# A change to a kernel

A Trainium2 kernel in Tile for eight cores. Each change is traced through the code before it is run; then its result is given, and at the end why.

## The inputs

From the reference program:

~~~python
kernel_name = 'mk_xattn_ffn_d1_seqx_r2_a79cbe'
~~~

The reference program's inputs, by name, type and shape, before any split over the cores:

~~~text
x: bfloat16 [16, 224, 512]
ctx_768: bfloat16 [16, 750, 384]
L0_xattn_Wq: bfloat16 [512, 512]
L0_xattn_bq: bfloat16 [512]
L0_xattn_Wk: bfloat16 [512, 384]
L0_xattn_bk: bfloat16 [512]
L0_xattn_Wv: bfloat16 [512, 384]
L0_xattn_bv: bfloat16 [512]
L0_xattn_Wo: bfloat16 [512, 512]
L0_xattn_bo: bfloat16 [512]
L0_ffn_w1: bfloat16 [8, 512, 256]
L0_ffn_b1: bfloat16 [8, 256]
L0_ffn_w2: bfloat16 [8, 256, 512]
L0_ffn_b2: bfloat16 [8, 512]
L0_ffn_centroids: bfloat16 [8, 512]
L0_ffn_w_route: bfloat16 [8, 512]
~~~

## The kernel

This version passes the check below.

~~~python
import math
from concourse import mybir
from concourse.libnrt import PhysicalAddress, get_dma_mask_from_physical, logical_to_physical_core_id
from concourse.masks import make_identity
F32 = mybir.dt.float32
BF = mybir.dt.bfloat16
AF = mybir.ActivationFunctionType
ALU = mybir.AluOpType
CORES = 8
NB = 2
T = 224
TP = 112
D = 512
C = 384
KV = 750
JT = 125
NJ = 6
H = 16
E = 8
SCALE = 1.0 / (32.0 ** 0.5)
EPS = 1e-5
def input_shard_spec():
    s = ("core_a", "core_b", "hbm")
    return {"x": (s, None, None), "ctx_768": (s, None, None)}
def kernel(tc, ins, outs):
    nc = tc.nc
    ins = {k: v[tuple(slice(None) for _ in v.shape)] for k, v in ins.items()}
    out = outs[0][:, :, :]
    x, ctx = ins["x"], ins["ctx_768"]
    Wq, Wk, Wv, Wo = (ins["L0_xattn_W" + c] for c in "qkvo")
    bq, bk, bv, bo = (ins["L0_xattn_b" + c] for c in "qkvo")
    w1, b1, w2, b2 = (ins["L0_ffn_" + c] for c in ("w1", "b1", "w2", "b2"))
    cent, wroute = ins["L0_ffn_centroids"], ins["L0_ffn_w_route"]
    from contextlib import ExitStack
    with ExitStack() as es:
        cp = es.enter_context(tc.sbuf_pool(name="const", bufs=1))
        wk2 = es.enter_context(tc.sbuf_pool(name="work", bufs=2))
        pp = es.enter_context(tc.sbuf_pool(name="probs", bufs=4))
        ps_s = es.enter_context(tc.psum_pool(name="ps_s", bufs=2))
        ps_o = es.enter_context(tc.psum_pool(name="ps_o", bufs=1))
        ps_g = es.enter_context(tc.psum_pool(name="ps_g", bufs=3))
        def gen(shape, dt=F32):
            return ps_g.tile(shape, dt, name="gen", tag="gen")
        xt = [cp.tile([TP, 2, D], BF, name=f"x{b}") for b in range(NB)]
        small = cp.tile([28, 128], BF, name="small")
        rt = cp.tile([2 * E, D], BF, name="rt")
        bo_b = cp.tile([TP, D], BF, name="bo_b")
        b2p = cp.tile([128, D], BF, name="b2p")
        w1s = cp.tile([128, 4, E, 256], BF, name="w1s")
        w2s = cp.tile([128, 16, D], BF, name="w2s")
        WqT = cp.tile([128, 4, D], BF, name="WqT")
        WkT = cp.tile([128, 3, D], BF, name="WkT")
        WvT = cp.tile([128, 3, D], BF, name="WvT")
        WoT = cp.tile([128, 4, D], BF, name="WoT")
        ctxT = [cp.tile([128, 3, 752], BF, name=f"ctxT{b}") for b in range(NB)]
        ctx_f = ctx.rearrange("b s c -> (b s) c")
        off = [0, 2]
        nc.scalar.dma_start(out=xt[0][:], in_=x[0].rearrange("(t p) d -> p t d", p=TP))
        nc.sync.dma_start_transpose(out=WkT[:], in_=Wk)
        nc.sync.dma_start_transpose(out=ctxT[0][:], in_=ctx_f[0:752, :])
        nc.sync.dma_start_transpose(out=WqT[:], in_=Wq)
        nc.sync.dma_start_transpose(out=WvT[:], in_=Wv)
        nc.scalar.dma_start(out=small[0:4, :], in_=bq.rearrange("(m p) -> m p", p=128))
        nc.scalar.dma_start(out=small[4:8, :], in_=bk.rearrange("(m p) -> m p", p=128))
        nc.scalar.dma_start(out=small[8:12, :], in_=bv.rearrange("(m p) -> m p", p=128))
        nc.scalar.dma_start(out=small[12:28, :], in_=b1.rearrange("e (h p) -> (e h) p", p=128))
        nc.sync.dma_start_transpose(out=ctxT[1][:], in_=ctx_f[748:1500, :])
        nc.sync.dma_start_transpose(out=WoT[:], in_=Wo)
        ident = cp.tile([128, 128], BF, name="ident")
        make_identity(nc, ident[:])
        mhalf = cp.tile([128, 1], F32, name="mhalf")
        nc.gpsimd.memset(mhalf[:], -0.5)
        econst = cp.tile([128, E], F32, name="econst")
        nc.gpsimd.memset(econst[:], math.e)
        Vaug = [cp.tile([JT, NJ, H, 33], BF, name=f"V{b}") for b in range(NB)]
        for b in range(NB):
            nc.gpsimd.memset(Vaug[b][:, :, :, 32:33], 1.0)
        attnT = [cp.tile([128, 4, T], BF, name=f"attnT{b}") for b in range(NB)]
        x1 = [cp.tile([TP, 2, D], F32, name=f"x1{b}") for b in range(NB)]
        x1nT = [cp.tile([128, 4, T], BF, name=f"x1nT{b}") for b in range(NB)]
        gp = [cp.tile([TP, 2, 128], BF, name=f"gp{b}") for b in range(NB)]
        gB = [cp.tile([128, E, T], BF, name=f"gB{b}") for b in range(NB)]
        gT = [cp.tile([128, T], BF, name=f"gT{b}") for b in range(NB)]
        pre = [cp.tile([128, 16, T], BF, name=f"pre{b}") for b in range(NB)]
        for b in range(NB):
            nc.gpsimd.memset(gp[b][:], 0.0)
        nc.gpsimd.memset(b2p[:], 0.0)
        def late_loads():
            nc.sync.dma_start(out=xt[1][:], in_=x[1].rearrange("(t p) d -> p t d", p=TP))
            nc.sync.dma_start(out=bo_b[:], in_=bo.rearrange("(o d) -> o d", o=1).to_broadcast([TP, D]))
            nc.sync.dma_start(out=rt[0:E, :], in_=cent)
            nc.sync.dma_start(out=rt[E:2 * E, :], in_=wroute)
            nc.sync.dma_start(out=b2p[0:E, :], in_=b2)
            for e in range(E):
                nc.sync.dma_start(out=w1s[:, :, e, :], in_=w1[e].rearrange("(k p) h -> p k h", p=128))
            for i in range(4):
                nc.sync.dma_start(out=w2s[:, 4 * i:4 * i + 4, :],
                                  in_=w2[2 * i:2 * i + 2].rearrange("e (h p) d -> p (e h) d", p=128))
        cols = cp.tile([128, 28], F32, name="cols")
        wr = cp.tile([128, 4, 16], BF, name="wr")
        def rsqrt(ap, n):
            nc.gpsimd.tensor_tensor(ap, ap, mhalf[:n, :], ALU.pow)
        def bias_cols():
            pt = gen([128, 28], BF)
            nc.tensor.transpose(pt[:], small[:], ident[:28, :28])
            nc.vector.tensor_copy(cols[:], pt[:])
        def route_weights():
            csq = cp.tile([E, D], F32, name="csq")
            cn = cp.tile([E, 1], F32, name="cn")
            nc.gpsimd.tensor_tensor(csq[:], rt[0:E, :], rt[0:E, :], ALU.mult)
            nc.vector.reduce_sum(cn[:], csq[:], axis=mybir.AxisListType.X)
            nc.vector.tensor_scalar(cn[:], cn[:], 1e-24, None, ALU.max)
            rsqrt(cn[:], E)
            nc.vector.tensor_scalar(rt[0:E, :], rt[0:E, :], cn[:], None, ALU.mult)
        def route_weights_T():
            pr = gen([128, 4, 16], BF)
            for k in range(4):
                nc.tensor.transpose(pr[:, k, :], rt[:, k * 128:(k + 1) * 128], ident[:16, :16])
            nc.vector.tensor_copy(wr[:], pr[:])
        def layernorm(src, dst, tag):
            st = wk2.tile([TP, 6], F32, name="st", tag="st" + tag)
            mv = wk2.tile([TP, 2], F32, name="mv", tag="mv" + tag)
            rs = wk2.tile([TP, 1], F32, name="rs", tag="rs" + tag)
            nc.vector.bn_stats(st[:], src)
            nc.vector.bn_aggr(mv[:], st[:])
            nc.vector.tensor_scalar(rs[:], mv[:, 1:2], EPS, None, ALU.add)
            rsqrt(rs[:], TP)
            nc.vector.tensor_scalar(dst, src, mv[:, 0:1], rs[:], ALU.subtract, ALU.mult)
            return mv, rs
        xb = [cp.tile([TP, 2, D], F32, name=f"xb{b}") for b in range(NB)]
        xnT = [cp.tile([128, 4, T], BF, name=f"xnT{b}") for b in range(NB)]
        QT = [cp.tile([128, 4, T], BF, name=f"QT{b}") for b in range(NB)]
        KT = [cp.tile([128, 4, KV], BF, name=f"KT{b}") for b in range(NB)]
        def transposes(src, n=4):
            p = gen([128, n, TP], BF)
            for k in range(n):
                nc.tensor.transpose(p[:, k, :], src[:, k * 128:(k + 1) * 128], ident[:TP, :TP])
            return p
        xn1 = [cp.tile([TP, 2, D], BF, name=f"xn1{b}") for b in range(NB)]
        def ln1_stats(b):
            for t in range(2):
                layernorm(xt[b][:, t, :], xn1[b][:, t, :], "1")
                nc.gpsimd.tensor_tensor(xb[b][:, t, :], xt[b][:, t, :], bo_b[:], ALU.add)
        def ln1_T(b, t):
            p = transposes(xn1[b][:, t, :])
            nc.vector.tensor_copy(xnT[b][:, :, t * TP:(t + 1) * TP], p[:])
        def qproj(b, m2):
            p = gen([128, 2, T])
            for i in range(2):
                m = m2 * 2 + i
                for k in range(4):
                    nc.tensor.matmul(p[:, i, :], lhsT=WqT[:, k, m * 128:(m + 1) * 128],
                                     rhs=xnT[b][:, k, :], start=(k == 0), stop=(k == 3))
            nc.vector.tensor_tensor(
                QT[b][:, m2 * 2:m2 * 2 + 2, :], p[:],
                cols[:, m2 * 2:m2 * 2 + 2].unsqueeze(2).to_broadcast([128, 2, T]), ALU.add)
        def kproj(b, g, h):
            p = gen([128, 375])
            for k in range(3):
                nc.tensor.matmul(p[:], lhsT=WkT[:, k, g * 128:(g + 1) * 128],
                                 rhs=ctxT[b][:, k, off[b] + h * 375:off[b] + (h + 1) * 375],
                                 start=(k == 0), stop=(k == 2))
            nc.vector.tensor_scalar(KT[b][:, g, h * 375:(h + 1) * 375], p[:],
                                    cols[:, 4 + g:5 + g], None, ALU.add)
        def vproj(b, j):
            p = gen([JT, D])
            for k in range(3):
                nc.tensor.matmul(p[:], lhsT=ctxT[b][:, k, off[b] + j * JT:off[b] + (j + 1) * JT],
                                 rhs=WvT[:, k, :], start=(k == 0), stop=(k == 2))
            nc.vector.tensor_copy(Vaug[b][:, j, :, 0:32], p[:].rearrange("p (h d) -> p h d", d=32))
        attn = [cp.tile([128, 2, D], BF, name=f"attn{b}") for b in range(NB)]
        def scores(b, g, r):
            pts = [ps_s.tile([JT, 2, 512], F32, name="s", tag="s") for _ in range(2)]
            for jj in range(2):
                j = r * 2 + jj
                for hh in range(4):
                    nc.tensor.matmul(pts[hh // 2][:, hh % 2, jj * T:(jj + 1) * T],
                                     lhsT=KT[b][32 * hh:32 * hh + 32, g, j * JT:(j + 1) * JT],
                                     rhs=QT[b][32 * hh:32 * hh + 32, g, :],
                                     start=True, stop=True)
            pbs = []
            for half in range(2):
                pb = pp.tile([JT, 2, 2, T], BF, name="pb", tag="pb")
                nc.scalar.activation(
                    pb[:], pts[half][:, :, 0:2 * T].rearrange("p h (j t) -> p h j t", t=T),
                    AF.Exp, scale=SCALE)
                pbs.append(pb)
            return pbs
        opool = {}
        def av(b, g, r, pbs):
            if r == 0:
                opool["o"] = ps_o.tile([128, 2, 4, 33], F32, name="o", tag="o")
            o = opool["o"]
            first = r == 0
            for half in range(2):
                for h2 in range(2):
                    hh = half * 2 + h2
                    for jj in range(2):
                        j = r * 2 + jj
                        for qt in range(2):
                            nc.tensor.matmul(o[:, qt, hh, :],
                                             lhsT=pbs[half][:, h2, jj, qt * 96:qt * 96 + 128],
                                             rhs=Vaug[b][:, j, g * 4 + hh, :],
                                             start=first, stop=(j == NJ - 1), skip_group_check=True)
                            first = False
            if r == 2:
                rc = wk2.tile([128, 2, 4], F32, name="rc", tag="rc")
                nc.vector.reciprocal(rc[:], o[:, :, :, 32])
                nc.vector.tensor_tensor(
                    attn[b][:, :, g * 128:(g + 1) * 128].rearrange("p q (h d) -> p q h d", d=32),
                    o[:, :, :, 0:32], rc[:].unsqueeze(3).to_broadcast([128, 2, 4, 32]), ALU.mult)
        def attn_T(b, g):
            p = gen([128, 2, 128], BF)
            for qt in range(2):
                nc.tensor.transpose(p[:, qt, :], attn[b][:, qt, g * 128:(g + 1) * 128], ident[:])
            nc.vector.tensor_scalar(attnT[b][:, g, 0:128], p[:, 0, :], cols[:, 8 + g:9 + g], None, ALU.add)
            nc.vector.tensor_scalar(attnT[b][:, g, 128:T], p[:, 1, 32:128], cols[:, 8 + g:9 + g], None, ALU.add)
        ln2 = {}
        def wo(b, t):
            p = gen([TP, D])
            for g in range(4):
                nc.tensor.matmul(p[:], lhsT=attnT[b][:, g, t * TP:(t + 1) * TP], rhs=WoT[:, g, :],
                                 start=(g == 0), stop=(g == 3))
            nc.vector.tensor_tensor(x1[b][:, t, :], p[:], xb[b][:, t, :], ALU.add)
            xn = wk2.tile([TP, D], BF, name="x1n", tag="x1n")
            ln2[b, t] = (xn, *layernorm(x1[b][:, t, :], xn[:], "2"))
        def x1n_T(b, t):
            p = transposes(ln2[b, t][0])
            nc.vector.tensor_copy(x1nT[b][:, :, t * TP:(t + 1) * TP], p[:])
        def logits(b, t):
            _, mv, rs = ln2[b, t]
            pl = gen([TP, 16])
            for k in range(4):
                nc.tensor.matmul(pl[:], lhsT=x1nT[b][:, k, t * TP:(t + 1) * TP], rhs=wr[:, k, :],
                                 start=(k == 0), stop=(k == 3))
            lg = wk2.tile([TP, 16], F32, name="lg", tag="lg")
            nc.vector.tensor_copy(lg[:], pl[:])
            inv = wk2.tile([TP, 1], F32, name="inv", tag="inv")
            nc.vector.tensor_tensor(inv[:], rs[:], rs[:], ALU.mult)
            nc.vector.tensor_scalar(inv[:], inv[:], mv[:, 1:2], float(D), ALU.mult, ALU.mult)
            nc.vector.tensor_scalar(inv[:], inv[:], 1e-24, None, ALU.max)
            rsqrt(inv[:], TP)
            l8 = wk2.tile([TP, E], F32, name="l8", tag="l8")
            nc.vector.scalar_tensor_tensor(l8[:], lg[:, 0:E], inv[:], lg[:, E:16], ALU.mult, ALU.add)
            m8 = wk2.tile([TP, E], F32, name="m8", tag="m8")
            nc.vector.max(m8[:], l8[:])
            lm = wk2.tile([TP, E], F32, name="lm", tag="lm")
            nc.vector.tensor_scalar(lm[:], l8[:], m8[:, 0:1], None, ALU.subtract)
            ex = wk2.tile([TP, E], F32, name="ex", tag="ex")
            nc.gpsimd.tensor_tensor(ex[:], econst[:TP, :], lm[:], ALU.pow)
            gm = wk2.tile([TP, E], F32, name="gm", tag="gm")
            sm = wk2.tile([TP, 1], F32, name="sm", tag="sm")
            nc.vector.scalar_tensor_tensor(gm[:], l8[:], m8[:, 1:2], ex[:], ALU.is_ge, ALU.mult, accum_out=sm[:])
            nc.vector.reciprocal(sm[:], sm[:])
            nc.vector.tensor_scalar(gp[b][:, t, 0:E], gm[:], sm[:], None, ALU.mult)
        def gates_T(b, t):
            p = gen([128, TP], BF)
            nc.tensor.transpose(p[:], gp[b][:, t, :], ident[:TP, :TP])
            nc.vector.tensor_copy(gT[b][:, t * TP:(t + 1) * TP], p[:])
        def gates_B(b, t):
            for e4 in range(2):
                p = gen([128, 4, TP])
                for e in range(4):
                    c = e4 * 4 + e
                    nc.tensor.matmul(p[:, e, :], lhsT=gp[b][:, t, c:c + 1].to_broadcast([TP, 128]),
                                     rhs=ident[:TP, :TP], start=True, stop=True)
                nc.vector.tensor_copy(gB[b][:, e4 * 4:e4 * 4 + 4, t * TP:(t + 1) * TP], p[:])
        def w1mm(b, e):
            p = gen([128, 2, T])
            for h in range(2):
                for k in range(4):
                    nc.tensor.matmul(p[:, h, :], lhsT=w1s[:, k, e, h * 128:(h + 1) * 128], rhs=x1nT[b][:, k, :],
                                     start=(k == 0), stop=(k == 3))
            return p
        def gate_mul(b, e):
            nc.vector.tensor_tensor(pre[b][:, 2 * e:2 * e + 2, :], pre[b][:, 2 * e:2 * e + 2, :],
                                    gB[b][:, e:e + 1, :].to_broadcast([128, 2, T]), ALU.mult)
        def ffn1_early(b, e):
            p = w1mm(b, e)
            nc.vector.tensor_tensor(
                pre[b][:, 2 * e:2 * e + 2, :], p[:],
                cols[:, 12 + 2 * e:14 + 2 * e].unsqueeze(2).to_broadcast([128, 2, T]), ALU.add)
        def gelu_early(b, n):
            for q in range(16 // n):
                sl = slice(q * n, (q + 1) * n)
                nc.scalar.activation(pre[b][:, sl, :], pre[b][:, sl, :], AF.Gelu)
                for e in range(q * n // 2, (q + 1) * n // 2):
                    gate_mul(b, e)
        def ffn1(b, e):
            p = w1mm(b, e)
            for h in range(2):
                kt = 2 * e + h
                nc.scalar.activation(pre[b][:, kt, :], p[:, h, :], AF.Gelu, bias=cols[:, 12 + kt:13 + kt])
        def ffn2(b, t, dst, c0=0, c1=D):
            p = gen([TP, c1 - c0])
            for k in range(16):
                nc.tensor.matmul(p[:], lhsT=pre[b][:, k, t * TP:(t + 1) * TP], rhs=w2s[:, k, c0:c1],
                                 start=(k == 0), stop=False)
            nc.tensor.matmul(p[:], lhsT=gT[b][:, t * TP:(t + 1) * TP], rhs=b2p[:, c0:c1], start=False, stop=True)
            nc.vector.tensor_tensor(dst, p[:], x1[b][:, t, c0:c1], ALU.add)
        HC = D // 2
        y = [cp.tile([TP, 2, D], BF, name="y0"), cp.tile([TP, D], BF, name="y1"),
             cp.tile([TP, HC], BF, name="y2"), cp.tile([TP, HC], BF, name="y3")]
        rv = [cp.tile([TP, CORES, 2, D], BF, name="rv0"), cp.tile([TP, CORES, D], BF, name="rv1"),
              cp.tile([TP, CORES, HC], BF, name="rv2"), cp.tile([TP, CORES, HC], BF, name="rv3")]
        ET = mybir.EngineType
        with tc.manual_schedule(engines={ET.PE, ET.Activation, ET.SP}):
            late_loads()
            bias_cols()
            ln1_stats(0)
            kproj(0, 0, 0)
            kproj(0, 0, 1)
            kproj(0, 1, 0)
            ln1_T(0, 0)
            ln1_T(0, 1)
            kproj(0, 1, 1)
            qproj(0, 0)
            pend = scores(0, 0, 0)
            route_weights()
            ln1_stats(1)
            fill = []
            fill.append([lambda: vproj(0, 0), lambda: vproj(0, 1)])
            fill.append([lambda: vproj(0, 2), lambda: vproj(0, 3)])
            fill.append([lambda: vproj(0, 4), lambda: vproj(0, 5)])
            fill.append([lambda: qproj(0, 1), lambda: kproj(0, 2, 0)])
            fill.append([lambda: kproj(0, 2, 1), lambda: ln1_T(1, 0)])
            fill.append([lambda: kproj(0, 3, 0), lambda: kproj(0, 3, 1)])
            fill.append([lambda: ln1_T(1, 1), lambda: qproj(1, 0)])
            fill.append([lambda: qproj(1, 1), lambda: kproj(1, 0, 0)])
            fill.append([lambda: kproj(1, 0, 1), lambda: vproj(1, 0)])
            fill.append([lambda: vproj(1, 1), lambda: vproj(1, 2)])
            fill.append([lambda: route_weights_T(), lambda: vproj(1, 3), lambda: attn_T(0, 0)])
            fill.append([lambda: vproj(1, 4), lambda: vproj(1, 5), lambda: attn_T(0, 1)])
            fill.append([lambda: kproj(1, 1, 0), lambda: kproj(1, 1, 1), lambda: attn_T(0, 2)])
            fill.append([lambda: attn_T(0, 3), lambda: wo(0, 0), lambda: wo(0, 1)])
            fill.append([lambda: kproj(1, 2, 0), lambda: kproj(1, 2, 1)])
            fill.append([lambda: x1n_T(0, 0), lambda: x1n_T(0, 1), lambda: kproj(1, 3, 0)])
            fill.append([lambda: logits(0, 0), lambda: logits(0, 1), lambda: ffn1_early(0, 0)])
            fill.append([lambda: kproj(1, 3, 1), lambda: ffn1_early(0, 1)])
            fill.append([lambda: gates_B(0, 0), lambda: gates_T(0, 0), lambda: ffn1_early(0, 2)])
            fill.append([lambda: gates_B(0, 1), lambda: gates_T(0, 1), lambda: ffn1_early(0, 3)])
            fill.append([lambda: ffn1_early(0, 4)])
            fill.append([lambda: ffn1_early(0, 5)])
            fill.append([lambda: ffn1_early(0, 6)])
            fill.append([lambda: ffn1_early(0, 7)])
            rounds = [(b, g, r) for b in range(NB) for g in range(4) for r in range(3)]
            for i, rd in enumerate(rounds):
                for f in fill[i]:
                    f()
                nxt = scores(*rounds[i + 1]) if i + 1 < len(rounds) else None
                av(*rd, pend)
                pend = nxt
                if i == 20:
                    attn_T(1, 0)
                    attn_T(1, 1)
            gelu_early(0, 4)
            attn_T(1, 2)
            attn_T(1, 3)
            wo(1, 0)
            wo(1, 1)
            ffn2(0, 0, y[0][:, 0, :])
            x1n_T(1, 0)
            x1n_T(1, 1)
            ffn2(0, 1, y[0][:, 1, :])
            logits(1, 0)
            logits(1, 1)
            ffn1(1, 0)
            ffn1(1, 1)
            gates_B(1, 0)
            gates_B(1, 1)
            gates_T(1, 0)
            gates_T(1, 1)
            gate_mul(1, 0)
            gate_mul(1, 1)
            for e in range(2, E):
                ffn1(1, e)
                gate_mul(1, e)
            ffn2(1, 0, y[1][:])
            ffn2(1, 1, y[2][:], 0, HC)
            ffn2(1, 1, y[3][:], HC, D)
        ov = out.rearrange("(r b) (t p) d -> b t p r d", b=2, p=TP)
        with tc.collective(replica_groups=[list(range(8))], shared_outs=[t[:] for t in rv], sems=4) as cc:
            for arm in tc.SwitchCoreId([ET.Pool, ET.SP], n=128):
                me = arm.logical
                rank = me % CORES
                base = me - rank
                def phys(r):
                    return logical_to_physical_core_id(base + r, arm.node_id_4)
                dst = PhysicalAddress.from_phys(phys(0), node_id=arm.node_id_4)
                mask = get_dma_mask_from_physical(phys(rank), phys(0))
                for i in range(4):
                    cc.remote_dma(rv[i][:, rank], y[i][:], remote_sem=cc.sems[i],
                                  pid=dst.pnc, routing_id=dst.rid, dma_engine_mask=mask)
                if rank == 0:
                    n = sum(bin(get_dma_mask_from_physical(phys(r), phys(0))).count("1") for r in range(CORES))
                    for i in range(4):
                        cc.wait_inc(cc.sems[i], n, acquire=[rv[i][:]])
                    for t in range(2):
                        nc.sync.dma_start(out=ov[0, t], in_=rv[0][:, :, t, :])
                    nc.sync.dma_start(out=ov[1, 0], in_=rv[1][:])
                    nc.sync.dma_start(out=ov[1, 1][:, :, 0:HC], in_=rv[2][:])
                    nc.sync.dma_start(out=ov[1, 1][:, :, HC:D], in_=rv[3][:])
~~~

## The check

Each version is built for the chip and then run in the instruction-level simulator with its race detector on. The run must end, and the outputs must be finite and agree with the reference within bounds. A version can fail by a data race, a semaphore race, a deadlock, NaN or inf, wrong values, a read of memory that it has not written, or a refusal by the build. The simulator fills memory that was never written with NaN and refuses most reads of bytes that still belong to an earlier tile. Tile gives a tile its slot at its first write; tiles of one tag take their slots in the order in which the code first writes them, while other ready work may be reordered; a deadlock over slots is found when the kernel is built.

## Change 1, to the kernel above

~~~diff
--- before.py
+++ after.py
@@ -1,5 +1,5 @@
 import math
-from concourse import mybir
+from concourse import bass, mybir
 from concourse.libnrt import PhysicalAddress, get_dma_mask_from_physical, logical_to_physical_core_id
 from concourse.masks import make_identity
 F32 = mybir.dt.float32
@@ -19,11 +19,13 @@
 E = 8
 SCALE = 1.0 / (32.0 ** 0.5)
 EPS = 1e-5
+RMIN, RMAX = 1e-25, 1e25
 def input_shard_spec():
     s = ("core_a", "core_b", "hbm")
     return {"x": (s, None, None), "ctx_768": (s, None, None)}
 def kernel(tc, ins, outs):
     nc = tc.nc
+    ET = mybir.EngineType
     ins = {k: v[tuple(slice(None) for _ in v.shape)] for k, v in ins.items()}
     out = outs[0][:, :, :]
     x, ctx = ins["x"], ins["ctx_768"]
@@ -35,6 +37,7 @@
     with ExitStack() as es:
         cp = es.enter_context(tc.sbuf_pool(name="const", bufs=1))
         wk2 = es.enter_context(tc.sbuf_pool(name="work", bufs=2))
+        fb = es.enter_context(tc.sbuf_pool(name="fb", bufs=1))
         pp = es.enter_context(tc.sbuf_pool(name="probs", bufs=4))
         ps_s = es.enter_context(tc.psum_pool(name="ps_s", bufs=2))
         ps_o = es.enter_context(tc.psum_pool(name="ps_o", bufs=1))
@@ -68,9 +71,9 @@
         nc.sync.dma_start_transpose(out=WoT[:], in_=Wo)
         ident = cp.tile([128, 128], BF, name="ident")
         make_identity(nc, ident[:])
-        mhalf = cp.tile([128, 1], F32, name="mhalf")
+        mhalf = cp.tile([128, 2], F32, name="mhalf")
         nc.gpsimd.memset(mhalf[:], -0.5)
-        econst = cp.tile([128, E], F32, name="econst")
+        econst = cp.tile([128, 2, E], F32, name="econst")
         nc.gpsimd.memset(econst[:], math.e)
         Vaug = [cp.tile([JT, NJ, H, 33], BF, name=f"V{b}") for b in range(NB)]
         for b in range(NB):
@@ -99,34 +102,37 @@
         cols = cp.tile([128, 28], F32, name="cols")
         wr = cp.tile([128, 4, 16], BF, name="wr")
         def rsqrt(ap, n):
-            nc.gpsimd.tensor_tensor(ap, ap, mhalf[:n, :], ALU.pow)
+            nc.gpsimd.tensor_tensor(ap, ap, mhalf[:n, 0:1], ALU.pow)
         def bias_cols():
             pt = gen([128, 28], BF)
             nc.tensor.transpose(pt[:], small[:], ident[:28, :28])
             nc.vector.tensor_copy(cols[:], pt[:])
-        def route_weights():
-            csq = cp.tile([E, D], F32, name="csq")
-            cn = cp.tile([E, 1], F32, name="cn")
+        csq = cp.tile([E, D], BF, name="csq")
+        cn = cp.tile([E, 1], F32, name="cn")
+        def route_a():
             nc.gpsimd.tensor_tensor(csq[:], rt[0:E, :], rt[0:E, :], ALU.mult)
+        def route_b():
             nc.vector.reduce_sum(cn[:], csq[:], axis=mybir.AxisListType.X)
             nc.vector.tensor_scalar(cn[:], cn[:], 1e-24, None, ALU.max)
             rsqrt(cn[:], E)
+        def route_c():
             nc.vector.tensor_scalar(rt[0:E, :], rt[0:E, :], cn[:], None, ALU.mult)
         def route_weights_T():
             pr = gen([128, 4, 16], BF)
             for k in range(4):
                 nc.tensor.transpose(pr[:, k, :], rt[:, k * 128:(k + 1) * 128], ident[:16, :16])
             nc.vector.tensor_copy(wr[:], pr[:])
-        def layernorm(src, dst, tag):
-            st = wk2.tile([TP, 6], F32, name="st", tag="st" + tag)
-            mv = wk2.tile([TP, 2], F32, name="mv", tag="mv" + tag)
-            rs = wk2.tile([TP, 1], F32, name="rs", tag="rs" + tag)
-            nc.vector.bn_stats(st[:], src)
-            nc.vector.bn_aggr(mv[:], st[:])
-            nc.vector.tensor_scalar(rs[:], mv[:, 1:2], EPS, None, ALU.add)
-            rsqrt(rs[:], TP)
-            nc.vector.tensor_scalar(dst, src, mv[:, 0:1], rs[:], ALU.subtract, ALU.mult)
-            return mv, rs
+        def ln_stats(b, src, tag):
+            mv = cp.tile([TP, 2, 2], F32, name=f"mv{tag}{b}")
+            rs = cp.tile([TP, 2], F32, name=f"rs{tag}{b}")
+            def stat(t):
+                st = wk2.tile([TP, 6], F32, name="st", tag="st")
+                nc.vector.bn_stats(st[:], src[:, t, :])
+                nc.vector.bn_aggr(mv[:, t, :], st[:])
+            def rstd(t0, t1):
+                nc.vector.tensor_scalar(rs[:, t0:t1], mv[:, t0:t1, 1], EPS, None, ALU.add)
+                nc.gpsimd.tensor_tensor(rs[:, t0:t1], rs[:, t0:t1], mhalf[:TP, 0:t1 - t0], ALU.pow)
+            return mv, rs, stat, rstd
         xb = [cp.tile([TP, 2, D], F32, name=f"xb{b}") for b in range(NB)]
         xnT = [cp.tile([128, 4, T], BF, name=f"xnT{b}") for b in range(NB)]
         QT = [cp.tile([128, 4, T], BF, name=f"QT{b}") for b in range(NB)]
@@ -137,9 +143,19 @@
                 nc.tensor.transpose(p[:, k, :], src[:, k * 128:(k + 1) * 128], ident[:TP, :TP])
             return p
         xn1 = [cp.tile([TP, 2, D], BF, name=f"xn1{b}") for b in range(NB)]
-        def ln1_stats(b):
+        ln1 = [ln_stats(b, xt[b], "a") for b in range(NB)]
+        def ln1_a(b):
+            _, _, stat, rstd = ln1[b]
+            stat(0)
+            stat(1)
+            rstd(0, 2)
+        def ln1_b(b):
+            mv, rs, _, _ = ln1[b]
             for t in range(2):
-                layernorm(xt[b][:, t, :], xn1[b][:, t, :], "1")
+                nc.vector.tensor_scalar(xn1[b][:, t, :], xt[b][:, t, :], mv[:, t, 0:1], rs[:, t:t + 1],
+                                        ALU.subtract, ALU.mult)
+        def resid(b):
+            for t in range(2):
                 nc.gpsimd.tensor_tensor(xb[b][:, t, :], xt[b][:, t, :], bo_b[:], ALU.add)
         def ln1_T(b, t):
             p = transposes(xn1[b][:, t, :])
@@ -187,6 +203,68 @@
                 pbs.append(pb)
             return pbs
         opool = {}
+        rcs = [cp.tile([128, 4, 2, 4], F32, name=f"rcs{b}") for b in range(NB)]
+        cnt = [cp.tile([128, 2], BF, name=f"cnt{b}") for b in range(NB)]
+        scr = cp.tile([128, 32], F32, name="scr")
+        nok = [cp.tile([1, 1], mybir.dt.int32, name=f"nok{b}") for b in range(NB)]
+        ones = cp.tile([128, 128], BF, name="ones")
+        nc.gpsimd.memset(ones[:], 1.0)
+        hmask = cp.tile([128, 4], F32, name="hmask")
+        nc.gpsimd.memset(hmask[:], 0.0)
+        for hh in range(4):
+            nc.gpsimd.memset(hmask[32 * hh:32 * hh + 32, hh:hh + 1], 1.0)
+        def guard_count(b):
+            fl = rcs[b][:].rearrange("p g q h -> p (g q h)")
+            nc.vector.tensor_scalar(scr[:], fl, RMIN, 0.0, ALU.is_ge, ALU.add, accum_out=cnt[b][:, 0:1])
+            nc.vector.tensor_scalar(scr[:], fl, RMAX, 0.0, ALU.is_le, ALU.add, accum_out=cnt[b][:, 1:2])
+        def guard_sum(b):
+            p = gen([128, 2])
+            nc.tensor.matmul(p[:], lhsT=ones[:], rhs=cnt[b][:], start=True, stop=True)
+            with nc.allow_low_precision("exact small integer counts"):
+                nc.vector.tensor_reduce(nok[b][:], p[0:1, :], axis=mybir.AxisListType.X, op=ALU.add)
+        def fallback(b):
+            ev = nc.values_load(nok[b][:], engines=[ET.PE, ET.Activation, ET.DVE])
+            with tc.If(ev < 2 * 128 * 32):
+                af = fb.tile([TP, 2, D], BF, name="af", tag="af")
+                with tc.For_i(0, 4) as g:
+                    with tc.For_i(0, 4) as hh:
+                        qm = fb.tile([128, T], BF, name="qm", tag="qm")
+                        nc.vector.tensor_scalar(
+                            qm[:], QT[b][:].rearrange("p g t -> p (g t)")[:, bass.ds(g * T, T)],
+                            hmask[:, bass.ds(hh, 1)], None, ALU.mult)
+                        for t in range(2):
+                            s = ps_s.tile([TP, 2, 512], F32, name="s", tag="s")
+                            for c in range(2):
+                                nc.tensor.matmul(
+                                    s[:, c, 0:375], lhsT=qm[:, t * TP:(t + 1) * TP],
+                                    rhs=KT[b][:].rearrange("p g j -> p (g j)")[:, bass.ds(g * KV + c * 375, 375)],
+                                    start=True, stop=True)
+                            m = fb.tile([TP, 1], F32, name="m", tag="m")
+                            nc.vector.tensor_reduce(m[:], s[:, :, 0:375], axis=mybir.AxisListType.XY, op=ALU.max)
+                            nc.vector.tensor_scalar(m[:], m[:], -SCALE, None, ALU.mult)
+                            pf = fb.tile([TP, KV], BF, name="pf", tag="pf")
+                            nc.scalar.activation(pf[:].rearrange("p (c j) -> p c j", c=2), s[:, :, 0:375],
+                                                 AF.Exp, bias=m[:], scale=SCALE)
+                            pT = gen([JT, NJ, TP], BF)
+                            for j in range(NJ):
+                                nc.tensor.transpose(pT[:, j, :], pf[:, j * JT:(j + 1) * JT], ident[:TP, :TP])
+                            pTs = fb.tile([JT, NJ, TP], BF, name="pTs", tag="pTs")
+                            nc.vector.tensor_copy(pTs[:], pT[:])
+                            o = gen([TP, 33])
+                            for j in range(NJ):
+                                nc.tensor.matmul(
+                                    o[:], lhsT=pTs[:, j, :],
+                                    rhs=Vaug[b][:].rearrange("p j h d -> p j (h d)")[
+                                        :, j, bass.ds((g * 4 + hh) * 33, 33)],
+                                    start=(j == 0), stop=(j == NJ - 1))
+                            r1 = fb.tile([TP, 1], F32, name="r1", tag="r1")
+                            nc.vector.reciprocal(r1[:], o[:, 32:33])
+                            nc.vector.tensor_scalar(af[:, t, bass.ds((g * 4 + hh) * 32, 32)], o[:, 0:32],
+                                                    r1[:], None, ALU.mult)
+                for t in range(2):
+                    p = transposes(af[:, t, :])
+                    nc.vector.tensor_tensor(attnT[b][:, :, t * TP:(t + 1) * TP], p[:],
+                                            cols[:, 8:12].unsqueeze(2).to_broadcast([128, 4, TP]), ALU.add)
         def av(b, g, r, pbs):
             if r == 0:
                 opool["o"] = ps_o.tile([128, 2, 4, 33], F32, name="o", tag="o")
@@ -204,55 +282,66 @@
                                              start=first, stop=(j == NJ - 1), skip_group_check=True)
                             first = False
             if r == 2:
-                rc = wk2.tile([128, 2, 4], F32, name="rc", tag="rc")
-                nc.vector.reciprocal(rc[:], o[:, :, :, 32])
+                rc = rcs[b][:, g]
+                nc.vector.reciprocal(rc, o[:, :, :, 32])
                 nc.vector.tensor_tensor(
                     attn[b][:, :, g * 128:(g + 1) * 128].rearrange("p q (h d) -> p q h d", d=32),
-                    o[:, :, :, 0:32], rc[:].unsqueeze(3).to_broadcast([128, 2, 4, 32]), ALU.mult)
+                    o[:, :, :, 0:32], rc.unsqueeze(3).to_broadcast([128, 2, 4, 32]), ALU.mult)
         def attn_T(b, g):
             p = gen([128, 2, 128], BF)
             for qt in range(2):
                 nc.tensor.transpose(p[:, qt, :], attn[b][:, qt, g * 128:(g + 1) * 128], ident[:])
             nc.vector.tensor_scalar(attnT[b][:, g, 0:128], p[:, 0, :], cols[:, 8 + g:9 + g], None, ALU.add)
             nc.vector.tensor_scalar(attnT[b][:, g, 128:T], p[:, 1, 32:128], cols[:, 8 + g:9 + g], None, ALU.add)
-        ln2 = {}
-        def wo(b, t):
-            p = gen([TP, D])
+        ln2 = [ln_stats(b, x1[b], "b") for b in range(NB)]
+        x1n = xn1
+        inv = [cp.tile([TP, 2], F32, name=f"inv{b}") for b in range(NB)]
+        lg = [cp.tile([TP, 2, 16], F32, name=f"lg{b}") for b in range(NB)]
+        l8 = [cp.tile([TP, 2, E], F32, name=f"l8{b}") for b in range(NB)]
+        m8 = [cp.tile([TP, 2, E], F32, name=f"m8{b}") for b in range(NB)]
+        ex = [cp.tile([TP, 2, E], F32, name=f"ex{b}") for b in range(NB)]
+        sm = [cp.tile([TP, 2], F32, name=f"sm{b}") for b in range(NB)]
+        def wo(b, t, p):
             for g in range(4):
-                nc.tensor.matmul(p[:], lhsT=attnT[b][:, g, t * TP:(t + 1) * TP], rhs=WoT[:, g, :],
+                nc.tensor.matmul(p, lhsT=attnT[b][:, g, t * TP:(t + 1) * TP], rhs=WoT[:, g, :],
                                  start=(g == 0), stop=(g == 3))
-            nc.vector.tensor_tensor(x1[b][:, t, :], p[:], xb[b][:, t, :], ALU.add)
-            xn = wk2.tile([TP, D], BF, name="x1n", tag="x1n")
-            ln2[b, t] = (xn, *layernorm(x1[b][:, t, :], xn[:], "2"))
+            nc.vector.tensor_tensor(x1[b][:, t, :], p, xb[b][:, t, :], ALU.add)
+            ln2[b][2](t)
+        def ln2_rstd(b, t0, t1):
+            ln2[b][3](t0, t1)
+        def ln2_norm(b, t):
+            mv, rs, _, _ = ln2[b]
+            nc.vector.tensor_scalar(x1n[b][:, t, :], x1[b][:, t, :], mv[:, t, 0:1], rs[:, t:t + 1],
+                                    ALU.subtract, ALU.mult)
         def x1n_T(b, t):
-            p = transposes(ln2[b, t][0])
+            p = transposes(x1n[b][:, t, :])
             nc.vector.tensor_copy(x1nT[b][:, :, t * TP:(t + 1) * TP], p[:])
+        def invnorm(b):
+            mv, rs, _, _ = ln2[b]
+            nc.vector.tensor_tensor(inv[b][:], rs[:], rs[:], ALU.mult)
+            nc.vector.tensor_tensor(inv[b][:], inv[b][:], mv[:, :, 1], ALU.mult)
+            nc.vector.tensor_scalar(inv[b][:], inv[b][:], float(D), 1e-24, ALU.mult, ALU.max)
+            nc.gpsimd.tensor_tensor(inv[b][:], inv[b][:], mhalf[:TP, :], ALU.pow)
         def logits(b, t):
-            _, mv, rs = ln2[b, t]
             pl = gen([TP, 16])
             for k in range(4):
                 nc.tensor.matmul(pl[:], lhsT=x1nT[b][:, k, t * TP:(t + 1) * TP], rhs=wr[:, k, :],
                                  start=(k == 0), stop=(k == 3))
-            lg = wk2.tile([TP, 16], F32, name="lg", tag="lg")
-            nc.vector.tensor_copy(lg[:], pl[:])
-            inv = wk2.tile([TP, 1], F32, name="inv", tag="inv")
-            nc.vector.tensor_tensor(inv[:], rs[:], rs[:], ALU.mult)
-            nc.vector.tensor_scalar(inv[:], inv[:], mv[:, 1:2], float(D), ALU.mult, ALU.mult)
-            nc.vector.tensor_scalar(inv[:], inv[:], 1e-24, None, ALU.max)
-            rsqrt(inv[:], TP)
-            l8 = wk2.tile([TP, E], F32, name="l8", tag="l8")
-            nc.vector.scalar_tensor_tensor(l8[:], lg[:, 0:E], inv[:], lg[:, E:16], ALU.mult, ALU.add)
-            m8 = wk2.tile([TP, E], F32, name="m8", tag="m8")
-            nc.vector.max(m8[:], l8[:])
-            lm = wk2.tile([TP, E], F32, name="lm", tag="lm")
-            nc.vector.tensor_scalar(lm[:], l8[:], m8[:, 0:1], None, ALU.subtract)
-            ex = wk2.tile([TP, E], F32, name="ex", tag="ex")
-            nc.gpsimd.tensor_tensor(ex[:], econst[:TP, :], lm[:], ALU.pow)
-            gm = wk2.tile([TP, E], F32, name="gm", tag="gm")
-            sm = wk2.tile([TP, 1], F32, name="sm", tag="sm")
-            nc.vector.scalar_tensor_tensor(gm[:], l8[:], m8[:, 1:2], ex[:], ALU.is_ge, ALU.mult, accum_out=sm[:])
-            nc.vector.reciprocal(sm[:], sm[:])
-            nc.vector.tensor_scalar(gp[b][:, t, 0:E], gm[:], sm[:], None, ALU.mult)
+            nc.vector.tensor_copy(lg[b][:, t, :], pl[:])
+        def gates_a(b):
+            for t in range(2):
+                nc.vector.scalar_tensor_tensor(l8[b][:, t, :], lg[b][:, t, 0:E], inv[b][:, t:t + 1],
+                                               lg[b][:, t, E:16], ALU.mult, ALU.add)
+                nc.vector.max(m8[b][:, t, :], l8[b][:, t, :])
+                nc.vector.tensor_scalar(ex[b][:, t, :], l8[b][:, t, :], m8[b][:, t, 0:1], None, ALU.subtract)
+            nc.gpsimd.tensor_tensor(ex[b][:], econst[:TP, :, :], ex[b][:], ALU.pow)
+        def gates_b(b):
+            for t in range(2):
+                nc.vector.scalar_tensor_tensor(ex[b][:, t, :], l8[b][:, t, :], m8[b][:, t, 1:2], ex[b][:, t, :],
+                                               ALU.is_ge, ALU.mult, accum_out=sm[b][:, t:t + 1])
+            nc.vector.reciprocal(sm[b][:], sm[b][:])
+            for t in range(2):
+                nc.vector.tensor_scalar(gp[b][:, t, 0:E], ex[b][:, t, :], sm[b][:, t:t + 1], None, ALU.mult)
         def gates_T(b, t):
             p = gen([128, TP], BF)
             nc.tensor.transpose(p[:], gp[b][:, t, :], ident[:TP, :TP])
@@ -265,84 +354,86 @@
                     nc.tensor.matmul(p[:, e, :], lhsT=gp[b][:, t, c:c + 1].to_broadcast([TP, 128]),
                                      rhs=ident[:TP, :TP], start=True, stop=True)
                 nc.vector.tensor_copy(gB[b][:, e4 * 4:e4 * 4 + 4, t * TP:(t + 1) * TP], p[:])
-        def w1mm(b, e):
-            p = gen([128, 2, T])
+        def w1mm(b, e, p):
             for h in range(2):
                 for k in range(4):
                     nc.tensor.matmul(p[:, h, :], lhsT=w1s[:, k, e, h * 128:(h + 1) * 128], rhs=x1nT[b][:, k, :],
                                      start=(k == 0), stop=(k == 3))
-            return p
-        def gate_mul(b, e):
-            nc.vector.tensor_tensor(pre[b][:, 2 * e:2 * e + 2, :], pre[b][:, 2 * e:2 * e + 2, :],
-                                    gB[b][:, e:e + 1, :].to_broadcast([128, 2, T]), ALU.mult)
+        def gate_mul(b, e, eng):
+            eng.tensor_tensor(pre[b][:, 2 * e:2 * e + 2, :], pre[b][:, 2 * e:2 * e + 2, :],
+                              gB[b][:, e:e + 1, :].to_broadcast([128, 2, T]), ALU.mult)
         def ffn1_early(b, e):
-            p = w1mm(b, e)
+            p = gen([128, 2, T])
+            w1mm(b, e, p)
             nc.vector.tensor_tensor(
                 pre[b][:, 2 * e:2 * e + 2, :], p[:],
                 cols[:, 12 + 2 * e:14 + 2 * e].unsqueeze(2).to_broadcast([128, 2, T]), ALU.add)
-        def gelu_early(b, n):
-            for q in range(16 // n):
-                sl = slice(q * n, (q + 1) * n)
-                nc.scalar.activation(pre[b][:, sl, :], pre[b][:, sl, :], AF.Gelu)
-                for e in range(q * n // 2, (q + 1) * n // 2):
-                    gate_mul(b, e)
-        def ffn1(b, e):
-            p = w1mm(b, e)
+        def gelu_early(b, e0, e1):
+            nc.scalar.activation(pre[b][:, 2 * e0:2 * e1, :], pre[b][:, 2 * e0:2 * e1, :], AF.Gelu)
+        def gelu_psum(b, e, p):
             for h in range(2):
                 kt = 2 * e + h
                 nc.scalar.activation(pre[b][:, kt, :], p[:, h, :], AF.Gelu, bias=cols[:, 12 + kt:13 + kt])
-        def ffn2(b, t, dst, c0=0, c1=D):
-            p = gen([TP, c1 - c0])
-            for k in range(16):
-                nc.tensor.matmul(p[:], lhsT=pre[b][:, k, t * TP:(t + 1) * TP], rhs=w2s[:, k, c0:c1],
-                                 start=(k == 0), stop=False)
-            nc.tensor.matmul(p[:], lhsT=gT[b][:, t * TP:(t + 1) * TP], rhs=b2p[:, c0:c1], start=False, stop=True)
-            nc.vector.tensor_tensor(dst, p[:], x1[b][:, t, c0:c1], ALU.add)
+        def ffn2_mm(b, t, p, k0, k1, c0=0, c1=D):
+            if k0 == 0:
+                nc.tensor.matmul(p, lhsT=gT[b][:, t * TP:(t + 1) * TP], rhs=b2p[:, c0:c1], start=True, stop=False)
+            for k in range(k0, k1):
+                nc.tensor.matmul(p, lhsT=pre[b][:, k, t * TP:(t + 1) * TP], rhs=w2s[:, k, c0:c1],
+                                 start=False, stop=(k == 15))
+        def ffn2_out(b, t, p, dst, c0=0, c1=D):
+            nc.vector.tensor_tensor(dst, p, x1[b][:, t, c0:c1], ALU.add)
         HC = D // 2
         y = [cp.tile([TP, 2, D], BF, name="y0"), cp.tile([TP, D], BF, name="y1"),
              cp.tile([TP, HC], BF, name="y2"), cp.tile([TP, HC], BF, name="y3")]
         rv = [cp.tile([TP, CORES, 2, D], BF, name="rv0"), cp.tile([TP, CORES, D], BF, name="rv1"),
               cp.tile([TP, CORES, HC], BF, name="rv2"), cp.tile([TP, CORES, HC], BF, name="rv3")]
-        ET = mybir.EngineType
-        with tc.manual_schedule(engines={ET.PE, ET.Activation, ET.SP}):
+        with tc.manual_schedule(engines={ET.PE, ET.Activation, ET.SP, ET.DVE, ET.Pool}):
             late_loads()
             bias_cols()
-            ln1_stats(0)
+            ln1_a(0)
             kproj(0, 0, 0)
+            ln1_b(0)
             kproj(0, 0, 1)
             kproj(0, 1, 0)
+            kproj(0, 1, 1)
             ln1_T(0, 0)
             ln1_T(0, 1)
-            kproj(0, 1, 1)
             qproj(0, 0)
+            vproj(0, 0)
             pend = scores(0, 0, 0)
-            route_weights()
-            ln1_stats(1)
-            fill = []
-            fill.append([lambda: vproj(0, 0), lambda: vproj(0, 1)])
-            fill.append([lambda: vproj(0, 2), lambda: vproj(0, 3)])
-            fill.append([lambda: vproj(0, 4), lambda: vproj(0, 5)])
-            fill.append([lambda: qproj(0, 1), lambda: kproj(0, 2, 0)])
-            fill.append([lambda: kproj(0, 2, 1), lambda: ln1_T(1, 0)])
-            fill.append([lambda: kproj(0, 3, 0), lambda: kproj(0, 3, 1)])
-            fill.append([lambda: ln1_T(1, 1), lambda: qproj(1, 0)])
-            fill.append([lambda: qproj(1, 1), lambda: kproj(1, 0, 0)])
-            fill.append([lambda: kproj(1, 0, 1), lambda: vproj(1, 0)])
-            fill.append([lambda: vproj(1, 1), lambda: vproj(1, 2)])
-            fill.append([lambda: route_weights_T(), lambda: vproj(1, 3), lambda: attn_T(0, 0)])
-            fill.append([lambda: vproj(1, 4), lambda: vproj(1, 5), lambda: attn_T(0, 1)])
-            fill.append([lambda: kproj(1, 1, 0), lambda: kproj(1, 1, 1), lambda: attn_T(0, 2)])
-            fill.append([lambda: attn_T(0, 3), lambda: wo(0, 0), lambda: wo(0, 1)])
-            fill.append([lambda: kproj(1, 2, 0), lambda: kproj(1, 2, 1)])
-            fill.append([lambda: x1n_T(0, 0), lambda: x1n_T(0, 1), lambda: kproj(1, 3, 0)])
-            fill.append([lambda: logits(0, 0), lambda: logits(0, 1), lambda: ffn1_early(0, 0)])
-            fill.append([lambda: kproj(1, 3, 1), lambda: ffn1_early(0, 1)])
-            fill.append([lambda: gates_B(0, 0), lambda: gates_T(0, 0), lambda: ffn1_early(0, 2)])
-            fill.append([lambda: gates_B(0, 1), lambda: gates_T(0, 1), lambda: ffn1_early(0, 3)])
-            fill.append([lambda: ffn1_early(0, 4)])
-            fill.append([lambda: ffn1_early(0, 5)])
-            fill.append([lambda: ffn1_early(0, 6)])
-            fill.append([lambda: ffn1_early(0, 7)])
+            hold = {}
+            def fl(*fs):
+                return list(fs)
+            def c(f, *a):
+                return lambda: f(*a)
+            def g512():
+                return gen([TP, D])[:]
+            fill = [
+                fl(c(vproj, 0, 1)),
+                fl(c(vproj, 0, 2), c(vproj, 0, 3)),
+                fl(c(vproj, 0, 4), c(vproj, 0, 5)),
+                fl(c(qproj, 0, 1), c(kproj, 0, 2, 0)),
+                fl(c(kproj, 0, 2, 1), c(ln1_a, 1), c(resid, 0)),
+                fl(c(kproj, 0, 3, 0), c(ln1_b, 1), c(kproj, 0, 3, 1), c(route_a), c(resid, 1)),
+                fl(c(ln1_T, 1, 0), c(ln1_T, 1, 1), c(qproj, 1, 0), c(route_b)),
+                fl(c(qproj, 1, 1), c(kproj, 1, 0, 0), c(route_c)),
+                fl(c(kproj, 1, 0, 1), c(vproj, 1, 0), c(route_weights_T)),
+                fl(c(vproj, 1, 1), c(vproj, 1, 2)),
+                fl(c(vproj, 1, 3), c(vproj, 1, 4)),
+                fl(c(vproj, 1, 5), c(kproj, 1, 1, 0), c(attn_T, 0, 0), c(attn_T, 0, 1)),
+                fl(c(kproj, 1, 1, 1), c(guard_count, 0), c(attn_T, 0, 2), c(attn_T, 0, 3), c(guard_sum, 0)),
+                fl(c(kproj, 1, 2, 0), c(kproj, 1, 2, 1), c(fallback, 0)),
+                fl(lambda: wo(0, 0, g512()), lambda: wo(0, 1, g512()), c(ln2_rstd, 0, 0, 2)),
+                fl(c(kproj, 1, 3, 0), c(ln2_norm, 0, 0), c(ln2_norm, 0, 1), c(invnorm, 0)),
+                fl(c(kproj, 1, 3, 1), c(x1n_T, 0, 0), c(x1n_T, 0, 1)),
+                fl(c(ffn1_early, 0, 0), c(logits, 0, 0), c(logits, 0, 1), c(gates_a, 0)),
+                fl(c(ffn1_early, 0, 1)),
+                fl(c(ffn1_early, 0, 2), c(gates_b, 0)),
+                fl(c(gates_B, 0, 0), c(gates_B, 0, 1), c(gates_T, 0, 0), c(gates_T, 0, 1)),
+                fl(c(ffn1_early, 0, 3)),
+                fl(c(ffn1_early, 0, 4), c(attn_T, 1, 0), c(attn_T, 1, 1)),
+                fl(c(ffn1_early, 0, 5), c(attn_T, 1, 2)),
+            ]
             rounds = [(b, g, r) for b in range(NB) for g in range(4) for r in range(3)]
             for i, rd in enumerate(rounds):
                 for f in fill[i]:
@@ -350,34 +441,72 @@
                 nxt = scores(*rounds[i + 1]) if i + 1 < len(rounds) else None
                 av(*rd, pend)
                 pend = nxt
-                if i == 20:
-                    attn_T(1, 0)
-                    attn_T(1, 1)
-            gelu_early(0, 4)
-            attn_T(1, 2)
+            def s2(shape):
+                return ps_s.tile(shape, F32, name="s", tag="s")
+            guard_count(1)
+            gelu_early(0, 0, 2)
+            p6 = gen([128, 2, T])
+            w1mm(0, 6, p6)
+            gate_mul(0, 0, nc.gpsimd)
+            guard_sum(1)
             attn_T(1, 3)
-            wo(1, 0)
-            wo(1, 1)
-            ffn2(0, 0, y[0][:, 0, :])
+            p7 = gen([128, 2, T])
+            w1mm(0, 7, p7)
+            gelu_early(0, 2, 4)
+            fallback(1)
+            pw = s2([TP, 2, 512])
+            wo(1, 0, pw[:, 0, :])
+            ln2_rstd(1, 0, 1)
+            gate_mul(0, 1, nc.gpsimd)
+            gate_mul(0, 2, nc.gpsimd)
+            gelu_early(0, 4, 6)
+            gelu_psum(0, 6, p6)
+            gelu_psum(0, 7, p7)
+            wo(1, 1, pw[:, 1, :])
+            ln2_norm(1, 0)
+            ln2_rstd(1, 1, 2)
+            py = s2([TP, 2, 512])
+            gate_mul(0, 3, nc.vector)
+            ffn2_mm(0, 0, py[:, 0, :], 0, 8)
+            ln2_norm(1, 1)
+            gate_mul(0, 4, nc.vector)
+            gate_mul(0, 5, nc.vector)
             x1n_T(1, 0)
+            gate_mul(0, 6, nc.vector)
+            gate_mul(0, 7, nc.vector)
+            invnorm(1)
+            ffn2_mm(0, 0, py[:, 0, :], 8, 16)
+            ffn2_out(0, 0, py[:, 0, :], y[0][:, 0, :])
             x1n_T(1, 1)
-            ffn2(0, 1, y[0][:, 1, :])
             logits(1, 0)
+            ffn2_mm(0, 1, py[:, 1, :], 0, 4)
             logits(1, 1)
-            ffn1(1, 0)
-            ffn1(1, 1)
-            gates_B(1, 0)
-            gates_B(1, 1)
-            gates_T(1, 0)
-            gates_T(1, 1)
-            gate_mul(1, 0)
-            gate_mul(1, 1)
-            for e in range(2, E):
-                ffn1(1, e)
-                gate_mul(1, e)
-            ffn2(1, 0, y[1][:])
-            ffn2(1, 1, y[2][:], 0, HC)
-            ffn2(1, 1, y[3][:], HC, D)
+            gates_a(1)
+            ffn2_mm(0, 1, py[:, 1, :], 4, 16)
+            ffn2_out(0, 1, py[:, 1, :], y[0][:, 1, :])
+            gates_b(1)
+            for e in range(E):
+                if e % 2 == 0:
+                    pe = s2([128, 2, 512])
+                pv = pe[:, e % 2, 0:2 * T].rearrange("p (h t) -> p h t", t=T)
+                w1mm(1, e, pv)
+                gelu_psum(1, e, pv)
+                if e == 1:
+                    for t in range(2):
+                        gates_B(1, t)
+                        gates_T(1, t)
+                    gate_mul(1, 0, nc.vector)
+                if e >= 1:
+                    gate_mul(1, e, nc.vector)
+            p = g512()
+            ffn2_mm(1, 0, p, 0, 16)
+            ffn2_out(1, 0, p, y[1][:])
+            p = gen([TP, HC])[:]
+            ffn2_mm(1, 1, p, 0, 16, 0, HC)
+            ffn2_out(1, 1, p, y[2][:], 0, HC)
+            p = gen([TP, HC])[:]
+            ffn2_mm(1, 1, p, 0, 16, HC, D)
+            ffn2_out(1, 1, p, y[3][:], HC, D)
         ov = out.rearrange("(r b) (t p) d -> b t p r d", b=2, p=TP)
         with tc.collective(replica_groups=[list(range(8))], shared_outs=[t[:] for t in rv], sems=4) as cc:
             for arm in tc.SwitchCoreId([ET.Pool, ET.SP], n=128):
~~~

### Trace

1. The hunks, in the diff's order.
 - Imports `bass`; adds `RMIN, RMAX`; moves `ET` up.
 - New SBUF pool `fb`, bufs=1.
 - `mhalf` becomes [128,2], `econst` [128,2,E].
 - `route_weights` splits into `route_a/b/c`; `csq` becomes bf16.
 - `layernorm` becomes `ln_stats` with persistent `mv`, `rs`; `ln1_a/ln1_b/resid` follow.
 - New guard: `rcs`, `cnt`, `scr`, `nok`, `ones`, `hmask`, `guard_count`, `guard_sum`, and `fallback` with a `tc.If` and two nested `For_i`.
 - `av` writes its reciprocals to `rcs[b][:, g]`.
 - `wo`, `ln2_*`, `invnorm`, `gates_a/b` replace the per-call tiles; `x1n = xn1`.
 - `w1mm`, `gelu_psum`, `ffn2_mm` take a PSUM tile; the b2 matmul moves to the front.
 - `manual_schedule` now also covers DVE and Pool; the fill lists and the tail are rewritten with `s2` tiles from `ps_s`.

2. Space. SBUF bytes per partition: x, small, rt, bo_b, b2p 7424; w1s and w2s 32768; the four W*T 14336; ctxT 9024; ident, mhalf, econst 352; Vaug 12672; attnT 3584; x1 8192; x1nT 3584; gp 1024; gB 7168; gT 896; pre 14336; cols and wr 256; csq, cn, mv, rs 1312; xb 8192; xnT and QT 7168; KT 12000; xn1 and attn 8192; guard tiles 800; inv, lg, l8, m8, ex, sm 768; y 4096; rv 32768; st 64; `fb` 2048+448+32+1504+1344+32 = 5408; probs 7168. The sum is 203552. The Trainium skill's SBUF page gives about 208 KiB usable, 212992 bytes. About 9 KiB remain. PSUM: `ps_s` 2×2 banks, `ps_o` 1, `ps_g` 3, which is 8 of 8, as before. `pT` is 6·112·2 = 1344 bytes, under one bank.

3. Does full manual order on DVE and Pool block on a slot? One program order serves all engines, so only a tile whose last access comes after a blocked first write can deadlock. In the tail `p6` takes one `gen` slot, `guard_sum(1)` and `attn_T(1,3)` use others and finish, then `p7` takes one. Both stay live until `gelu_psum(0, 6, p6)` and `gelu_psum(0, 7, p7)`, which come after `fallback(1)`. One `gen` slot is left. In the fallback `pT` is read into `pTs` before `o` is first written, and `o` is read by the last `tensor_scalar` before the next `pT`. The final `transposes` are also one at a time. One slot suffices.

4. `ps_s`: `scores` holds two tiles, both read by `activation` within the same call. `fallback(0)` sits in fill 13, after the exps for round 13 were emitted and before `scores` for round 14, so its `s` has room. In the tail `pw` ends at `wo(1, 1, ...)`, `py` at `ffn2_out(0, 1, ...)`, and each `pe` covers e even and odd. At most two are live. In `pp`, `pend` and `nxt` hold four slots of four.

5. Are operands produced before use? `scores(0,1,0)` is issued at i=2; `kproj(0,1,0)` and `kproj(0,1,1)` are in the prologue. `scores(0,2,0)` at i=5 needs `qproj(0,1)` (fill 3) and `kproj(0,2,*)` (fills 3, 4). `scores(0,3,0)` at i=8 needs fill 5. `scores(1,0,0)` at i=11 needs qproj in fill 6 and kproj in fills 7, 8. `scores(1,1,0)` at i=14 needs fills 11, 12; `scores(1,2,0)` at i=17 needs fill 13; `scores(1,3,0)` at i=20 needs fills 15, 16. For `av`, vproj(0,0) is in the prologue, (0,1) in fill 0, the rest in fills 1 and 2; batch 1's six lie in fills 8 to 11, before i=12. All in time.

6. `guard_count(0)` in fill 12 reads `rcs[0]` for g=0..3; the last is written by `av` at i=11. `guard_count(1)` follows the whole loop, i=23 included. All 32 columns on 128 partitions are written.

7. Guard value. Denominators are sums of 750 exponentials, so reciprocals lie far inside 1e-25..1e25 for ordinary scores. Each column of `cnt` is 32, exact in bf16. `ones` sums 128 rows: 4096 and 4096, and `nok` is 8192. `ev < 2 * 128 * 32` is false, so the branch is skipped and `attnT` keeps `attn_T`'s values.

8. Legality of the guard. `cnt` is bf16 and receives `accum_out`; the accumulator note in the Trainium skill rejects int32 only, and bf16 also matches `ones` in the matmul. Could a low-precision check refuse it? The int32 `tensor_reduce` is wrapped in `allow_low_precision`; the `accum_out` lines are not. The printed code does not settle this, so it stays a residual risk. `hmask` memsets start at partitions 0, 32, 64, 96, inside SBUF. No Pool instruction touches PSUM.

9. Is the fallback consistent if built? It uses PE, Activation and DVE only, matching `engines=[ET.PE, ET.Activation, ET.DVE]`. Dynamic slices: `g * KV + c * 375` peaks at 2625, ending at 3000 = 4·750; `(g*4+hh)*33` peaks at 495, ending at 528 = 16·33; `g*T` ends at 896. All within bounds. Whether a loop barrier nested in a three-engine If builds is not shown by the printed lines.

10. PSUM state across `fallback(0)`: `o` for (1,0) is open in the `ps_o` bank, and the fallback's `start=True` matmuls go to `ps_s` and `gen` banks. The PSUM page limits a `first_mm` clear to its own bank, so the open sum survives.

11. `ffn2_mm` starts with gT·b2p at `start=True`, then k with `start=False` and a stop at k=15. For t=0 the halves 0–8 and 8–16 share `py[:, 0, :]`, exactly one bank; between them only `x1n_T(1,0)` writes, into `gen`. `py[:, 1, :]` is the other bank, interleaved with `logits`, again in `gen`. b2p rows above E are zeroed. No bits are cleared midway.

12. Gates. Batch 0: gelu covers e 0–1, 2–3, 4–5, then 6, 7 from PSUM; `gate_mul` runs once for each, 0–2 on Pool, the rest on DVE, each after its gelu. `ffn2_mm(…, 0, 8)` reads experts 0–3, multiplied by then; 8–16 comes after `gate_mul(0, 7, …)`. Batch 1: at e=0 none; at e=1 `gate_mul` for 0 and 1; then each e once. `gates_B(1, t)` follows `gates_b(1)`. No double multiplication.

13. Renamed storage. `x1n = xn1`: `ln2_norm(0, t)` in fill 15 overwrites after `ln1_T(0, *)`; `ln2_norm(1, t)` after fill 6. `xb[0]` is written in fill 4, read by `wo` in fill 14. `ln2_rstd(1,0,1)` and `(1,1,2)` fill both `rs` columns before `invnorm(1)`. In `invnorm`, `float(D), 1e-24, ALU.mult, ALU.max` equals the old sequence. `gates_a/b` compute the same quotient with `ex` in place, elementwise and aligned.

14. bf16 `csq`: each square is off by at most about 0.4%, averaged over 512 terms, then the result goes back to the bf16 `rt`. The added error in `cn` is below the rounding already present.

15. PSUM collisions: in the e loop Activation may read `pe` bank 0 while PE writes bank 1, which are different banks. Reuse of one bank is ordered by the tile accesses.

16. Weighing: no certain fault was found. The riskiest new access is the `gen` use inside `fallback(1)` with `p6` and `p7` held; it closes at `nc.vector.tensor_copy(pTs[:], pT[:])`, which ends `pT` before `o` is written. What remains is a build refusal around the bf16 `accum_out` or the loops under `tc.If`. The forecast is a pass.

Verdict before the run: it passes the check (chance of passing: 75 in 100).

### Result

The version deadlocked.

~~~text
concourse.bass_interp.DeadlockException: Deadlock detected!
Tile gen_1597 (needed by I-1561, BassTileConditionalBlock from kernel.py::227) is waiting for a slot of tag 'gen' (without tag= or offset=, a tile's tag is its name) of pool 'ps_g' (bufs=3); only 2 of that tag's slots are held (by gen_1528, gen_1546), but this control-flow block can't start until as many are free as its body uses.
If the tiles on a line above must be live at the same time, raise bufs= for their tag or give some of them another tag.
Core 0, ins I-1656, InstMatmult from kernel.py::306 deadlocked waiting for instruction I-1648, InstTensorTensor from kernel.py::266 to complete in instruction I-1656
Core 0, ins I-1656, InstMatmult from kernel.py::306 deadlocked waiting for instruction I-1617, InstMatmult from kernel.py::238 to start in instruction I-1656
Core 0, ins I-1656, InstMatmult from kernel.py::306 deadlocked waiting for instruction I-1561, BassTileConditionalBlock from kernel.py::227 to start in instruction I-1656
Core 0, ins I-1657, InstMatmult from kernel.py::306 deadlocked waiting for instruction I-1648, InstTensorTensor from kernel.py::266 to complete in instruction I-1657
Core 0, ins I-1657, InstMatmult from kernel.py::306 deadlocked waiting for instruction I-1617, InstMatmult from kernel.py::238 to start in instruction I-1657
Core 0, ins I-1657, InstMatmult from kernel.py::306 deadlocked waiting for instruction I-1656, InstMatmult from kernel.py::306 to start in instruction I-1657
Core 0, ins I-1658, InstMatmult from kernel.py::306 deadlocked waiting for instruction I-1657, InstMatmult from kernel.py::306 to start in instruction I-1658
Core 0, ins I-1659, InstMatmult from kernel.py::306 deadlocked waiting for instruction I-16
~~~

## Trying a fix

The message says that I-1561, the conditional block, needs a tile of tag `gen`. It cannot start until as many of the three slots are free as its body uses, and gen_1528 and gen_1546 hold two. In `fallback(1)` the body draws `pT`, `o` and the `transposes` tiles from that tag. The tail fills `p6` and `p7` before the call and reads them in `gelu_psum` after it, so these are the two holders. The matmuls of `wo` (I-1656) wait for the `attnT` write I-1648 inside the block. The message is cut at "I-16". Step 3 counted one slot as enough because the body's tiles follow each other, but the block can't start until as many slots are free as its body uses. One repair is to have both tiles read before the block. Freeing only one leaves two slots, which the printed text does not show to suffice.

~~~diff
--- before.py
+++ after.py
@@ -454,4 +454,6 @@
             w1mm(0, 7, p7)
             gelu_early(0, 2, 4)
+            gelu_psum(0, 6, p6)
+            gelu_psum(0, 7, p7)
             fallback(1)
             pw = s2([TP, 2, 512])
@@ -461,6 +463,4 @@
             gate_mul(0, 2, nc.gpsimd)
             gelu_early(0, 4, 6)
-            gelu_psum(0, 6, p6)
-            gelu_psum(0, 7, p7)
             wo(1, 1, pw[:, 1, :])
             ln2_norm(1, 0)
~~~

Both held tiles now have their last reads before the conditional block, and the tiles of `guard_sum(1)` and `attn_T(1, 3)` are read before it too, so all three `gen` slots can be free. `fallback(0)` has no such tile across it, and both `ps_s` slots are free at either call. Experts 6 and 7 are still multiplied after their gelu. No space is added. The remaining risk is a second fault in the guard or the nested loops that the deadlock hid. Chance of passing: 77 in 100.

The patched version was refused by the build.

~~~text
ValueError: tc.If if_I-927: instruction I-5564 in arm block tile_context_88_test_kernel_if_I-927_true executes on engine Pool, but the condition value is only available on Activation, DVE, PE — engines without the condition value skip the If's arms entirely, so this work would never execute and anything synchronizing with it would deadlock at the join. Make the condition value available on Pool (e.g. values_load(..., engines=...) or alloc_registers(..., engines=...) that include it), or move this work out of the If.
~~~

### A second try, on top of the first

The first fault is gone: the `gen` deadlock is no longer reported, and another fault that it hid now shows. The message concerns if_I-927, the `tc.If` of a `fallback` call, likely `fallback(0)`, since the block of `fallback(1)` was I-1561. Instruction I-5564 in its arm runs on Pool, but `values_load` gives `ev` only to PE, Activation and DVE. No line of the body names Pool. The arm does hold two nested `For_i` loops, whose back edge by default drains and synchronizes all five engines and resets semaphores per engine; I-5564 is likely part of that. Change 1 set this off with its `engines=` list. A repair must give the condition to every engine in the arm, or move that work out of the If, as the message says; the first is tried here. Pool alone would leave SP, which joins the same barrier, so both are added. The one line serves both calls.

~~~diff
--- before.py
+++ after.py
@@ -224,5 +224,5 @@
                 nc.vector.tensor_reduce(nok[b][:], p[0:1, :], axis=mybir.AxisListType.X, op=ALU.add)
         def fallback(b):
-            ev = nc.values_load(nok[b][:], engines=[ET.PE, ET.Activation, ET.DVE])
+            ev = nc.values_load(nok[b][:], engines=[ET.PE, ET.Activation, ET.DVE, ET.Pool, ET.SP])
             with tc.If(ev < 2 * 128 * 32):
                 af = fb.tile([TP, 2, D], BF, name="af", tag="af")
~~~

All five engines then hold the condition, so none skips an arm that contains loop work for it. `nok` depends on DVE and PE work emitted earlier, and the input loads on SP come before it, so no cycle of waits arises. No tile or slot is added. The risks left are a refusal of the nested loops or dynamic slices, or a race in the skipped-arm join, that the build had not yet reached. Chance of passing: 77 in 100.

The patched version passed the check.

The second run confirms that the patched version builds and passes the check; it was not run on a chip. The patch cures both faults. It gives up gelus 6 and 7 after `fallback(1)`: on Activation they now precede it. That I-5564 belongs to a loop's back edge is a guess at left-out lines. Whether SP, or moving both gelus, was needed is not proven, since no run tested either alone.

## Why change 1 failed

The message itself gives the rule for the first fault: a control-flow block "can't start until as many are free as its body uses". The kernel before the change held `gen` tiles too, but had no control-flow block among their uses, so no slots had to be free together at one point.

The second fault has its own rule, also from its message: engines without the condition value skip the arms of a `tc.If`, so work placed there on such an engine would never execute, and what synchronizes with it would deadlock at the join. The instructions that count are those in the built arm, not just those that the source names. An engine list read off the `nc.tensor`, `nc.scalar` and `nc.vector` lines of `fallback` is therefore too short here. The kernel before the change had no `tc.If`.

On a chip. The build stops while the instructions are being ordered, so no program exists and nothing reaches a chip.

The trace in hindsight. Step 3 went wrong. It found the right place, but counted the body as straight-line code, as if slots could be passed on inside the `tc.If` while other tiles stayed held outside. Step 16 repeated the claim and named `nc.vector.tensor_copy(pTs[:], pT[:])` as the closing line, which does not close it.

Step 9 said that the fallback uses PE, Activation and DVE only, which is false of the built arm, where I-5564 runs on Pool. It matched the engine list to the engines that the body names, and then left open whether a loop barrier in a three-engine If builds. That list was the second fault. The doubt deserved more weight in step 16: a loop whose back edge synchronizes all engines does not fit an If that three of them enter.

The 8192 count and the production order in step 5 recount correctly. The SBUF total of 203552 bytes in step 2 rounds the small tiles up to 32 bytes but not the two `KT` tiles, 6000 bytes each; with them at 6016 it is 203584, and about 9 KiB still remain. The bf16 `accum_out` doubted in step 8 caused neither failure and stands in the patched version. By step 7's count the arm is skipped for ordinary scores, so a pass says little about the values that the fallback would compute.

To carry over. When a change puts a Tile conditional or loop between the fill and the last read of pooled tiles, compare the slots free at its entry with what its body uses of that tag; reuse in sequence inside the body does not lower the entry requirement to one. Give the condition of a `tc.If` to every engine that works in its arms, counting the engines that a loop inside brings in.
